# Layer-norm pipeline of the first chunk reworked: four statistics banks, a deeper matmul schedule, and one more peeled phase-1 chunk

A Trainium2 kernel in raw Bass, reviewed for correctness before it was run.

## The reference

~~~python
import numpy as np
import jax
import jax.numpy as jnp
def _softmax(x, axis=-1):
    return jax.nn.softmax(x, axis=axis)
def _gelu(x):
    return jax.nn.gelu(x, approximate=True)
def _silu(x):
    return jax.nn.silu(x)
def _sigmoid(x):
    return jax.nn.sigmoid(x)
def _layernorm(x, axis=-1, eps=1e-05):
    m = jnp.mean(x, axis=axis, keepdims=True)
    v = jnp.var(x, axis=axis, keepdims=True)
    return (x - m) / jnp.sqrt(v + eps)
def _scatter_add(tgt, idx, src, axis=0):
    return tgt.at[idx].add(src)
def _segment_sum(src, seg, n):
    return jax.ops.segment_sum(src, seg, n)
kernel_name = 'mk_adj_preln_d2_adj_r2_4e5a16'
def setup_inputs(seed: int=0):
    np.random.seed(seed)
    _w = jnp.asarray
    def _rec_inputs():
        import jax
        import jax.numpy as jnp
        _gk = jax.random.key(seed)
        x = -0.000929 + 1 * jax.random.normal(jax.random.fold_in(_gk, 1), (8192, 128), jnp.float32)
        _w = (1.0 + jnp.arange(8192, dtype=jnp.float32)) ** (-0.5)
        _w = _w / _w.mean()
        _pij = jnp.clip(0.000488281 * _w[:, None] * _w[None, :], 0.0, 1.0)
        _a = jax.random.uniform(jax.random.fold_in(_gk, 2), (8192, 8192)) < _pij
        _a = jnp.logical_or(_a, jnp.eye(8192, dtype=bool))
        _af = _a.astype(jnp.float32)
        _af = _af * jax.random.uniform(jax.random.fold_in(_gk, 3), (8192, 8192), jnp.float32, 0.05, 1)
        adj = _af
        return (x, adj)
    x, adj = _rec_inputs()
    def _L0_gnn_setup():
        import jax, jax.numpy as jnp
        import numpy as np
        CUTOFF = 0.5
        key = jax.random.key(seed)
        k_z, k_d, k_w, k_mu, k_sg = jax.random.split(key, 5)
        N, D_IN, D_OUT = (4096, 128, 128)
        z = jax.random.normal(k_z, (N, D_IN), dtype=jnp.float32)
        dist_matrix = jax.random.uniform(k_d, (N, N), dtype=jnp.float32)
        W = jax.random.normal(k_w, (D_IN, D_OUT), dtype=jnp.float32)
        B = jnp.zeros((D_OUT,), dtype=jnp.float32)
        mu = jax.random.normal(k_mu, (1,), dtype=jnp.float32)
        sigma = jax.random.normal(k_sg, (1,), dtype=jnp.float32)
        return {'z': z, 'dist_matrix': dist_matrix, 'W': W, 'B': B, 'mu': mu, 'sigma': sigma}
    _L0_gnn_all = _L0_gnn_setup()
    _L0_gnn_in = {k: v for k, v in _L0_gnn_all.items() if k in ('W', 'B', 'mu', 'sigma')}
    del _L0_gnn_all
    def _L1_gnn_setup():
        import jax, jax.numpy as jnp
        import numpy as np
        N = 4096
        C_IN = 128
        C_OUT = 128
        key = jax.random.key(seed)
        k1, k2, k3, k4 = jax.random.split(key, 4)
        x = jax.random.normal(k1, (N, C_IN), dtype=jnp.float32)
        adj = jax.random.uniform(k2, (N, N), dtype=jnp.float32)
        mask = jax.random.uniform(k3, (N, N), dtype=jnp.float32)
        W = jax.random.normal(k4, (C_OUT, C_IN), dtype=jnp.float32) * (1.0 / np.sqrt(C_IN))
        return {'x': x, 'adj': adj, 'mask': mask, 'W': W}
    _L1_gnn_all = _L1_gnn_setup()
    _L1_gnn_in = {k: v for k, v in _L1_gnn_all.items() if k in ('W',)}
    del _L1_gnn_all
    return {'x': x, 'adj': adj, 'L0_gnn_W': _L0_gnn_in['W'], 'L0_gnn_B': _L0_gnn_in['B'], 'L0_gnn_mu': _L0_gnn_in['mu'], 'L0_gnn_sigma': _L0_gnn_in['sigma'], 'L1_gnn_W': _L1_gnn_in['W']}
def reference(x, adj, L0_gnn_W, L0_gnn_B, L0_gnn_mu, L0_gnn_sigma, L1_gnn_W):
    import jax
    import jax.numpy as jnp
    def _L0_gnn_ref(z, dist_matrix, W, B, mu, sigma):
        import jax, jax.numpy as jnp
        import numpy as np
        CUTOFF = 0.5
        N = dist_matrix.shape[0]
        h = z @ W + B
        mask = (dist_matrix < CUTOFF) & ~jnp.eye(N, dtype=bool)
        r = jnp.where(mask, dist_matrix, 1.0)
        sens = jnp.exp(-(1.0 / r - 1.0 / mu[0]) ** 2 / (2.0 * sigma[0] ** 2))
        S = jnp.where(mask, sens, 0.0)
        return S @ h
    def _L1_gnn_ref(x, adj, mask, W):
        import jax, jax.numpy as jnp
        import numpy as np
        N = 4096
        C_IN = 128
        C_OUT = 128
        n = adj.shape[0]
        adj_eff = adj * mask + jnp.eye(n, dtype=adj.dtype)
        h = jnp.einsum('nc,oc->no', x, W)
        return jnp.matmul(adj_eff, h)
    h = jnp.maximum(_layernorm(x, axis=-1), 0.0)
    x = x + _L0_gnn_ref(h, adj, L0_gnn_W, L0_gnn_B, L0_gnn_mu, L0_gnn_sigma)
    h = jnp.maximum(_layernorm(x, axis=-1), 0.0)
    x = x + _L1_gnn_ref(h, adj, adj, L1_gnn_W)
    return x
_drawn_inputs = setup_inputs
def setup_inputs(seed=0):
    import zlib
    import numpy as np
    out = dict(_drawn_inputs(seed))
    spreads = {'L0_gnn_B': (0.0, 0.8)}
    factors = {'L0_gnn_W': 7.581}
    for name, (base, spread) in spreads.items():
        noise = np.random.default_rng([zlib.crc32(name.encode()), seed]).standard_normal(out[name].shape)
        drawn = base * np.exp(spread * noise) if base else spread * noise
        out[name] = jnp.asarray(drawn.astype(out[name].dtype))
    for name, factor in factors.items():
        out[name] = (out[name] * factor).astype(out[name].dtype)
    return out
~~~

## The kernel before

This version passed the check below.

~~~python
from contextlib import ExitStack
import concourse.bass as bass
from concourse import mybir
ALU = mybir.AluOpType
ACT = mybir.ActivationFunctionType
F32 = mybir.dt.float32
P = 128
D = 128
N = 8192
CHUNK = 512
NC = N // CHUNK
G = CHUNK // P
TILE = G * CHUNK
GROUP = 4
NG = NC // GROUP
A_RING = 4
S_RING = 8
Q_RING = 2
DIAG = CHUNK + P
LN_EPS = 1e-5
CUTOFF = 0.5
TINY = 2.0 ** -60
def order_of(s):
    with_l2, without = iter(range(GROUP * s)), iter(range(GROUP * s, NC))
    n = GROUP * s
    return [next(with_l2) if (i + 1) * n // NC > i * n // NC else next(without) for i in range(NC)]
ORDER = [order_of(s) for s in range(NG)]
L2_BASE = [sum(GROUP * GROUP * r for r in range(s)) for s in range(NG + 1)]
L2_RANK = [[sum(J < GROUP * s for J in ORDER[s][:i]) for i in range(NC + 1)] for s in range(NG)]
PH1 = NC * NC
PH2_N = [NC - GROUP * s for s in range(NG)]
PH2_BASE = [GROUP * sum(PH2_N[:s]) for s in range(NG)]
def l2_before(s, c, i):
    return L2_BASE[s] + (c - GROUP * s) * (GROUP * s) + L2_RANK[s][i]
def l2_before_back(s, c, i, back):
    if i >= back:
        return l2_before(s, c, i - back)
    if isinstance(c, int):
        return l2_before((c - 1) // GROUP, c - 1, i - back + NC) if c else 0
    return l2_before(s, c - 1, i - back + NC)
def ph2_before(s, c, k):
    return PH2_BASE[s] + (c - GROUP * s) * PH2_N[s] + k
def phase1_chunks(eng, body):
    for s in range(NG):
        if s:
            body(s, GROUP * s)
        with eng.Fori(GROUP * s + 1, GROUP * (s + 1)) as c:
            body(s, c)
def phase2_pairs(eng, body, pair0_apart=True, last_apart=False):
    for s in range(NG):
        lo, hi = GROUP * s, GROUP * (s + 1)
        if (s == 0 and pair0_apart) or (s == NG - 1 and last_apart):
            for c in range(lo, hi, 2):
                body(s, c)
        else:
            with eng.Fori(lo // 2, hi // 2) as half:
                body(s, half * 2)
def gnn_program(nc, xT, adjT, W0, B0, mu, sigma, W1T, outT):
    with ExitStack() as ctx:
        def sb(name, shape):
            return ctx.enter_context(nc.sbuf_tensor(name, shape, F32))
        def bank(name):
            return ctx.enter_context(nc.psum_tensor(name, [P, CHUNK], F32))
        def sem(name):
            return ctx.enter_context(nc.semaphore(name))
        acc_dram = nc.dram_tensor("acc_dram", [D, N], F32).ap()
        a_ring = sb("a_ring", [P, A_RING * TILE + CHUNK])
        s_ring = sb("s_ring", [P, S_RING * TILE + CHUNK])
        q_ring = sb("q_ring", [P, Q_RING * TILE])
        h1 = sb("h1", [P, NC * G, D])
        h2 = sb("h2", [P, NC * G, D])
        x_buf = [sb(f"x_buf{n}", [D, CHUNK]) for n in range(2)]
        centred_buf = [sb(f"centred_buf{n}", [D, CHUNK]) for n in range(3)]
        square_buf = [sb(f"square_buf{n}", [D, CHUNK]) for n in range(2)]
        rstd_buf = [sb(f"rstd_buf{n}", [D, CHUNK]) for n in range(2)]
        normed_buf = [sb(f"normed_buf{n}", [D, CHUNK]) for n in range(2)]
        acc_buf = square_buf[1]
        acc_in = rstd_buf
        out_buf = normed_buf
        bias_rows = sb("bias_rows", [P, D])
        w0 = sb("w0", [D, D])
        w1 = sb("w1", [D, D])
        mean_of = sb("mean_of", [D, D])
        eye_strip = sb("eye_strip", [P, (2 * GROUP - 1) * P])
        small = sb("small", [P, 16])
        mu_c, sigma_c, inv_mu, neg_2c, var2, inv_var2, neg_k, c_sq, exp_bias, tiny_c, eps_c = (
            small[:, n:n + 1] for n in range(11))
        p_l1 = bank("p_l1")
        p_l2 = [bank("p_l2a"), bank("p_l2b")]
        p_stat = [bank("p_stat0"), bank("p_stat1")]
        p_proj = [bank("p_proj0"), bank("p_proj1")]
        a_loaded = [sem(f"a_loaded{n}") for n in range(A_RING)]
        x_loaded = [sem("x_loaded0"), sem("x_loaded1")]
        weights_loaded = sem("weights_loaded")
        params_loaded = sem("params_loaded")
        param_step = sem("param_step")
        strip_zeroed = sem("strip_zeroed")
        strip_ready = sem("strip_ready")
        diag_marked = sem("diag_marked")
        premasked = sem("premasked")
        ln_done = sem("ln_done")
        recip_done = sem("recip_done")
        squared = sem("squared")
        sens_done = sem("sens_done")
        s_used = sem("s_used")
        q_ready = sem("q_ready")
        q_used = sem("q_used")
        x1_added = sem("x1_added")
        acc_added = sem("acc_added")
        acc_stored = sem("acc_stored")
        mean_done = sem("mean_done")
        centred = sem("centred")
        dev_squared = sem("dev_squared")
        var_done = sem("var_done")
        log_var_done = sem("log_var_done")
        rstd_done = sem("rstd_done")
        normed = sem("normed")
        projected = sem("projected")
        h_ready = sem("h_ready")
        sq2_ready = sem("sq2_ready")
        eye_added = sem("eye_added")
        final_done = sem("final_done")
        acc_loaded = [sem("acc_loaded0"), sem("acc_loaded1")]
        out_stored = [sem("out_stored0"), sem("out_stored1")]
        def a_tile(slot):
            return a_ring[:, slot * TILE:(slot + 1) * TILE]
        def s_tile(slot):
            return s_ring[:, slot * TILE:(slot + 1) * TILE]
        def q_tile(slot):
            return q_ring[:, slot * TILE:(slot + 1) * TILE]
        def diagonal(ring, slot):
            v = ring[:, slot * TILE:slot * TILE + G * DIAG]
            return v.rearrange("p (g n) -> p g n", g=G)[:, :, 0:P]
        def eye_if_diagonal(J, c, s):
            first = c * P + (GROUP - 1 - J) * P
            return eye_strip[:, bass.ds(first, P)].unsqueeze(1).to_broadcast([P, G, P])
        def adj_tile(c, J):
            return adjT[bass.ds(c * NC + J, 1), :, :].rearrange("t p n -> p (t n)")
        def columns(dram, c):
            return dram[:, bass.ds(c * CHUNK, CHUNK)]
        block = ctx.enter_context(nc.Block())
        @block.sync
        def _(sp):
            def load_tile(s, c, i):
                J, t = ORDER[s][i], c * NC + i
                if not (isinstance(c, int) and t < A_RING):
                    n = l2_before_back(s, c, i, A_RING - 1)
                    if not isinstance(n, int):
                        sp.compute_val(n)
                    sp.wait_ge(premasked, t - A_RING + 1)
                    if not (isinstance(n, int) and n == 0):
                        sp.wait_ge(q_ready, n)
                sp.dma_start(a_tile(i % A_RING), adj_tile(c, J)).then_inc(a_loaded[i % A_RING], 16)
            def load_x(n):
                if n >= 2:
                    sp.wait_ge(centred, n - 1)
                sp.dma_start(x_buf[n % 2][:, :], columns(xT, n)).then_inc(x_loaded[n % 2], 16)
            load_x(0)
            sp.dma_start(mu_c, mu.partition_broadcast(P)).then_inc(params_loaded, 16)
            sp.dma_start(sigma_c, sigma.partition_broadcast(P)).then_inc(params_loaded, 16)
            load_tile(0, 0, 0)
            sp.dma_start(w0[:, :], W0).then_inc(weights_loaded, 16)
            sp.dma_start(w1[:, :], W1T).then_inc(weights_loaded, 16)
            sp.dma_start(bias_rows[:, :], B0.partition_broadcast(P)).then_inc(weights_loaded, 16)
            load_x(1)
            for i in range(1, NC):
                load_tile(0, 0, i)
                if 2 <= i:
                    load_x(i)
            def chunk(s, c):
                for i in range(NC):
                    load_tile(s, c, i)
                    if i == 3:
                        sp.wait_ge(centred, c + NC - 1)
                        sp.dma_start(x_buf[0][:, :], columns(xT, c - 1)).then_inc(x_loaded[0], 16)
                    if i == 9:
                        sp.wait_ge(acc_added, c)
                        sp.dma_start(columns(acc_dram, c - 1), acc_buf[:, :]).then_inc(acc_stored, 16)
            phase1_chunks(sp, chunk)
            sp.wait_ge(centred, 2 * NC - 1)
            sp.dma_start(x_buf[0][:, :], columns(xT, NC - 1)).then_inc(x_loaded[0], 16)
            def load_tile2(s, c, k):
                n = ph2_before(s, c, k)
                if isinstance(n, int) and n < A_RING:
                    sp.wait_ge(premasked, PH1 + n - A_RING + 1)
                    sp.wait_ge(q_ready, l2_before(NG - 1, NC - 1, NC + n - A_RING + 1))
                else:
                    sp.wait_ge(sq2_ready, n - A_RING + 1)
                sp.dma_start(a_tile(k % A_RING), adj_tile(c, GROUP * s + k)).then_inc(
                    a_loaded[k % A_RING], 16)
            def pair(s, c0):
                for c in (c0, c0 + 1):
                    for k in range(PH2_N[s]):
                        load_tile2(s, c, k)
                        if isinstance(c, int) and c == 0 and k == 9:
                            sp.wait_ge(acc_added, NC)
                            sp.dma_start(columns(acc_dram, NC - 1), acc_buf[:, :]).then_inc(
                                acc_stored, 16)
            phase2_pairs(sp, pair)
        @block.tensor
        def _(pe):
            def l1(s, c, i):
                J, t = ORDER[s][i], c * NC + i
                if isinstance(c, int) and c == 0:
                    pe.wait_ge(h_ready, J + 1)
                elif i == 0:
                    pe.wait_ge(x1_added, c)
                pe.wait_ge(sens_done, t + 1)
                for g in range(G):
                    last = pe.matmul(p_l1[:, :], h1[:, J * G + g, :],
                                     s_tile(i % S_RING)[:, g * CHUNK:(g + 1) * CHUNK],
                                     start=(i == 0 and g == 0), stop=(i == NC - 1 and g == G - 1))
                last.then_inc(s_used, 1)
            def l2(s, c, i):
                J, r = ORDER[s][i], L2_RANK[s][i]
                if r == 0:
                    pe.wait_ge(acc_added, c)
                pe.wait_ge(h_ready, NC + J + 1)
                pe.wait_ge(q_ready, l2_before(s, c, i) + 1)
                for g in range(G):
                    last = pe.matmul(p_l2[0][:, :], h2[:, J * G + g, :],
                                     q_tile(r % Q_RING)[:, g * CHUNK:(g + 1) * CHUNK],
                                     start=(r == 0 and g == 0),
                                     stop=(r == GROUP * s - 1 and g == G - 1))
                last.then_inc(q_used, 1)
            def mean(n, b):
                if not (isinstance(n, int) and n < 2):
                    pe.wait_ge(rstd_done, n if b is None else n - 1)
                b = b or 0
                pe.matmul(p_stat[b][:, :], mean_of[:, :], x_buf[b][:, :], start=True,
                          stop=True).then_inc(mean_done, 1)
            def variance(n, b):
                pe.wait_ge(dev_squared, n + 1)
                pe.matmul(p_stat[b][:, :], mean_of[:, :], square_buf[b][:, :], start=True,
                          stop=True).then_inc(var_done, 1)
            def project(n, b, w, apart):
                pe.wait_ge(normed, n + 1)
                if not (isinstance(n, int) and n < 2):
                    pe.wait_ge(h_ready, n - 1 if apart else n)
                for g in range(G):
                    last = pe.matmul(p_proj[b][:, g * P:(g + 1) * P],
                                     normed_buf[b][:, g * P:(g + 1) * P], w[:, :],
                                     start=True, stop=True)
                last.then_inc(projected, 1)
            pe.wait_ge(param_step, 2)
            for m in range(NC):
                pe.wait_ge(x_loaded[m % 2], 16 * (m // 2 + 1))
                mean(m, m % 2)
                if m >= 3:
                    l1(0, 0, m - 3)
                variance(m, m % 2)
                if m == 2:
                    pe.wait_ge(weights_loaded, 48)
                if m >= 2:
                    project(m - 2, m % 2, w0, True)
            l1(0, 0, NC - 3)
            project(NC - 2, 0, w0, True)
            project(NC - 1, 1, w0, True)
            l1(0, 0, NC - 2)
            l1(0, 0, NC - 1)
            def chunk(s, c):
                for i in range(NC):
                    l1(s, c, i)
                    if i == 0:
                        mean(c + NC - 1, None)
                    if ORDER[s][i] < GROUP * s:
                        l2(s, c, i)
                    if i == 3:
                        variance(c + NC - 1, 0)
                    if i == 6:
                        project(c + NC - 1, 0, w1, False)
            phase1_chunks(pe, chunk)
            def l2_rest(s, c, par, k):
                J, n = GROUP * s + k, ph2_before(s, c, k)
                if isinstance(c, int) and c == 0:
                    pe.wait_ge(h_ready, NC + J + 1)
                if k < GROUP:
                    pe.wait_ge(eye_added, c * GROUP + k + 1)
                else:
                    pe.wait_ge(sq2_ready, n + 1)
                slot = (par * PH2_N[s] + k) % S_RING
                for g in range(G):
                    last = pe.matmul(p_l2[1 - par][:, :], h2[:, J * G + g, :],
                                     s_tile(slot)[:, g * CHUNK:(g + 1) * CHUNK],
                                     start=(k == 0 and g == 0),
                                     stop=(k == PH2_N[s] - 1 and g == G - 1))
                last.then_inc(s_used, 1)
            def pair(s, c0):
                for par in range(2):
                    c = c0 + par
                    if isinstance(c, int) and c == 1:
                        pe.wait_ge(acc_added, NC)
                    if not (isinstance(c, int) and c < 2):
                        pe.wait_ge(final_done, c - 1)
                    for k in range(PH2_N[s]):
                        if isinstance(c, int) and c == 0 and k == 0:
                            pe.wait_ge(x1_added, NC)
                            mean(2 * NC - 1, None)
                        l2_rest(s, c, par, k)
                        if isinstance(c, int) and c == 0:
                            if k == 1:
                                variance(2 * NC - 1, 0)
                            if k == 6:
                                project(2 * NC - 1, 0, w1, False)
            phase2_pairs(pe, pair)
        @block.vector
        def _(dve):
            steps = [0]
            def small_step(instruction):
                steps[0] += 1
                instruction.then_inc(param_step, 1)
                dve.wait_ge(param_step, steps[0])
            dve.memset(eye_strip[:, :], 0.0).then_inc(strip_zeroed, 1)
            small_step(dve.memset(tiny_c, TINY))
            small_step(dve.memset(mean_of[:, :], 1.0 / D))
            small_step(dve.memset(eps_c, LN_EPS))
            dve.wait_ge(params_loaded, 32)
            small_step(dve.reciprocal(inv_mu, mu_c))
            small_step(dve.tensor_scalar(neg_2c, inv_mu, -2.0, None, ALU.mult))
            small_step(dve.tensor_tensor(var2, sigma_c, sigma_c, ALU.mult))
            small_step(dve.tensor_scalar(var2, var2, 2.0, None, ALU.mult))
            small_step(dve.reciprocal(inv_var2, var2))
            small_step(dve.tensor_scalar(neg_k, inv_var2, -1.0, None, ALU.mult))
            small_step(dve.tensor_tensor(c_sq, inv_mu, inv_mu, ALU.mult))
            small_step(dve.tensor_tensor(exp_bias, c_sq, neg_k, ALU.mult))
            dve.wait_ge(strip_ready, 1)
            def premask(s, c, i):
                J, t = ORDER[s][i], c * NC + i
                dve.wait_ge(a_loaded[i % A_RING], 16 * (c * (NC // A_RING) + i // A_RING + 1))
                if GROUP * s <= J < GROUP * (s + 1):
                    d = diagonal(a_ring, i % A_RING)
                    dve.tensor_tensor(d, d, eye_if_diagonal(J, c, s), ALU.add).then_inc(diag_marked, 1)
                    dve.wait_ge(diag_marked, c * GROUP + J - GROUP * s + 1)
                if not (isinstance(c, int) and t < S_RING):
                    dve.wait_ge(s_used, t - S_RING + 1)
                dve.scalar_tensor_tensor(out=s_tile(i % S_RING), in0=a_tile(i % A_RING), scalar=CUTOFF,
                                         in1=a_tile(i % A_RING), op0=ALU.is_lt,
                                         op1=ALU.mult).then_inc(premasked, 1)
            def square(t, slot):
                dve.wait_ge(recip_done, t + 1)
                v = s_tile(slot)
                dve.scalar_tensor_tensor(out=v, in0=v, scalar=neg_2c, in1=v, op0=ALU.add,
                                         op1=ALU.mult).then_inc(squared, 1)
            def centre(n, b, cb):
                dve.wait_ge(mean_done, n + 1)
                dve.tensor_tensor(centred_buf[cb][:, :], x_buf[b][:, :], p_stat[b][:, :],
                                  ALU.subtract).then_inc(centred, 1)
            def norm_relu(n, b, cb, apart):
                dve.wait_ge(rstd_done, n + 1)
                if not (isinstance(n, int) and n < 2):
                    dve.wait_ge(projected, n - 1 if apart else n)
                dve.scalar_tensor_tensor(out=normed_buf[b][:, :], in0=centred_buf[cb][:, :], scalar=0.0,
                                         in1=rstd_buf[b][:, :], op0=ALU.max,
                                         op1=ALU.mult).then_inc(normed, 1)
            def keep_h1(n):
                dve.wait_ge(projected, n + 1)
                if n == 0:
                    dve.wait_ge(weights_loaded, 48)
                dve.tensor_tensor(h1[:, n * G:(n + 1) * G, :],
                                  p_proj[n % 2][:, :].rearrange("p (g n) -> p g n", g=G),
                                  bias_rows[:, :].unsqueeze(1).to_broadcast([P, G, D]),
                                  ALU.add).then_inc(h_ready, 1)
            def keep_h2(c):
                dve.wait_ge(projected, c + NC + 1)
                dve.tensor_copy(h2[:, bass.ds(c * G, G), :],
                                p_proj[0][:, :].rearrange("p (g n) -> p g n", g=G)).then_inc(h_ready, 1)
            def add_x1(c):
                dve.wait_ge(s_used, (c + 1) * NC)
                dve.wait_ge(x_loaded[0], 16 * (c + NC // 2 + 1))
                dve.tensor_tensor(x_buf[0][:, :], p_l1[:, :], x_buf[0][:, :],
                                  ALU.add).then_inc(x1_added, 1)
            def add_acc(s, c, l2_tiles):
                dve.wait_ge(x1_added, c + 1)
                if not (isinstance(c, int) and c == 0):
                    dve.wait_ge(acc_stored, 16 * c)
                if s == 0:
                    dve.tensor_copy(acc_buf[:, :], x_buf[0][:, :]).then_inc(acc_added, 1)
                else:
                    dve.wait_ge(q_used, l2_tiles)
                    dve.tensor_tensor(acc_buf[:, :], p_l2[0][:, :], x_buf[0][:, :],
                                      ALU.add).then_inc(acc_added, 1)
            for i in range(NC):
                premask(0, 0, i)
                centre(i, i % 2, i % 3)
                if i >= 2:
                    square(i - 2, (i - 2) % S_RING)
                    norm_relu(i - 2, i % 2, (i - 2) % 3, True)
                if i >= 3:
                    keep_h1(i - 3)
            norm_relu(NC - 2, 0, (NC - 2) % 3, True)
            keep_h1(NC - 3)
            norm_relu(NC - 1, 1, (NC - 1) % 3, True)
            keep_h1(NC - 2)
            keep_h1(NC - 1)
            def chunk(s, c):
                before = (c - 1) // GROUP if isinstance(c, int) else s
                for i in range(NC):
                    premask(s, c, i)
                    if i == 3:
                        add_x1(c - 1)
                    square(c * NC + i - 2, (i - 2) % S_RING)
                    if i == 4:
                        add_acc(before, c - 1, l2_before(s, c, 0))
                    if i == 5:
                        centre(c + NC - 1, 0, 0)
                    if i == 9:
                        norm_relu(c + NC - 1, 0, 0, False)
                    if i == 11:
                        keep_h2(c - 1)
            phase1_chunks(dve, chunk)
            square(PH1 - 2, (NC - 2) % S_RING)
            square(PH1 - 1, (NC - 1) % S_RING)
            add_x1(NC - 1)
            add_acc(NG - 1, NC - 1, L2_BASE[NG])
            centre(2 * NC - 1, 0, 0)
            norm_relu(2 * NC - 1, 0, 0, False)
            keep_h2(NC - 1)
            def finish(s, c, c0, par):
                dve.wait_ge(s_used, PH1 + ph2_before(s, c, PH2_N[s]))
                dve.wait_ge(acc_loaded[par], 8 * c0 + 16)
                if not (isinstance(c0, int) and c0 == 0):
                    dve.wait_ge(out_stored[par], 8 * c0)
                dve.tensor_tensor(out_buf[par][:, :], p_l2[1 - par][:, :], acc_in[par][:, :],
                                  ALU.add).then_inc(final_done, 1)
            def pair(s, c0):
                for par in range(2):
                    finish(s, c0 + par, c0, par)
            phase2_pairs(dve, pair)
        @block.scalar
        def _(act):
            act.preload_act_table_set("natural_log_exp_and_others")
            act.wait_ge(param_step, 3)
            def log(c, i):
                act.wait_ge(premasked, c * NC + i + 1)
                v = s_tile(i % S_RING)
                act.activation(v, v, ACT.Ln, bias=tiny_c).then_inc(ln_done, 1)
            def reciprocal(t, slot):
                act.wait_ge(ln_done, t + 1)
                v = s_tile(slot)
                act.activation(v, v, ACT.Exp, scale=-1.0).then_inc(recip_done, 1)
            def sensitivity(t, slot):
                act.wait_ge(squared, t + 1)
                v = s_tile(slot)
                act.activation(v, v, ACT.Exp, bias=exp_bias, scale=neg_k).then_inc(sens_done, 1)
            def rstd(n, b, apart):
                act.wait_ge(var_done, n + 1)
                if not (isinstance(n, int) and n < 2):
                    act.wait_ge(normed, n - 1 if apart else n)
                act.activation(rstd_buf[b][:, :], p_stat[b][:, :], ACT.Ln,
                               bias=eps_c).then_inc(log_var_done, 1)
                act.wait_ge(log_var_done, n + 1)
                act.activation(rstd_buf[b][:, :], rstd_buf[b][:, :], ACT.Exp,
                               scale=-0.5).then_inc(rstd_done, 1)
            for i in range(NC):
                log(0, i)
                if i >= 1:
                    reciprocal(i - 1, (i - 1) % S_RING)
                    rstd(i - 1, (i - 1) % 2, True)
                if i == 2:
                    act.wait_ge(param_step, 11)
                if i >= 2:
                    sensitivity(i - 2, (i - 2) % S_RING)
            rstd(NC - 1, 1, True)
            def chunk(s, c):
                for i in range(NC):
                    log(c, i)
                    reciprocal(c * NC + i - 1, (i - 1) % S_RING)
                    sensitivity(c * NC + i - 2, (i - 2) % S_RING)
                    if i == 8:
                        rstd(c + NC - 1, 0, False)
            phase1_chunks(act, chunk)
            reciprocal(PH1 - 1, (NC - 1) % S_RING)
            sensitivity(PH1 - 2, (NC - 2) % S_RING)
            sensitivity(PH1 - 1, (NC - 1) % S_RING)
            def pair(s, c0):
                for par in range(2):
                    c = c0 + par
                    for k in range(PH2_N[s]):
                        n = ph2_before(s, c, k)
                        slot = (par * PH2_N[s] + k) % S_RING
                        act.wait_ge(a_loaded[k % A_RING],
                                    16 * (PH1 // A_RING + 1 + k // A_RING)
                                    + (16 // A_RING) * (PH2_BASE[s] + (c - GROUP * s) * PH2_N[s]))
                        act.wait_ge(s_used, PH1 + n - S_RING + 1)
                        act.activation(s_tile(slot), a_tile(k % A_RING),
                                       ACT.Square).then_inc(sq2_ready, 1)
                        if isinstance(c, int) and c == 0 and k == 7:
                            rstd(2 * NC - 1, 0, False)
            phase2_pairs(act, pair)
        @block.gpsimd
        def _(pool):
            pool.wait_ge(strip_zeroed, 1)
            eye = eye_strip[:, (GROUP - 1) * P:GROUP * P]
            pool.affine_select(out=eye, in_=eye, compare_op=ALU.not_equal, fill=1.0, base=0,
                               pattern=[[-1, P]], channel_multiplier=1).then_inc(strip_ready, 1)
            def square_deviation(n, b, cb, apart):
                pool.wait_ge(centred, n + 1)
                if not (isinstance(n, int) and n < 2):
                    pool.wait_ge(var_done, n - 1 if apart else n)
                pool.tensor_tensor(square_buf[b][:, :], centred_buf[cb][:, :], centred_buf[cb][:, :],
                                   ALU.mult).then_inc(dev_squared, 1)
            for n in range(NC):
                square_deviation(n, n % 2, n % 3, True)
            def square_adj(s, c, i):
                n, r = l2_before(s, c, i), L2_RANK[s][i]
                pool.wait_ge(a_loaded[i % A_RING], 16 * (c * (NC // A_RING) + i // A_RING + 1))
                if not (isinstance(n, int) and n < Q_RING):
                    pool.wait_ge(q_used, n - Q_RING + 1)
                a = a_tile(i % A_RING)
                pool.tensor_tensor(q_tile(r % Q_RING), a, a, ALU.mult).then_inc(q_ready, 1)
            def chunk(s, c):
                for i in range(NC):
                    if i == 6:
                        square_deviation(c + NC - 1, 0, 0, False)
                    if ORDER[s][i] < GROUP * s:
                        square_adj(s, c, i)
            phase1_chunks(pool, chunk)
            def load_acc(c, par, finished):
                pool.wait_ge(acc_stored, 16 * (c + 1))
                if finished is not None:
                    pool.wait_ge(final_done, finished)
                pool.dma_start(acc_in[par][:, :], columns(acc_dram, c)).then_inc(acc_loaded[par], 16)
            def store_out(c, par):
                pool.wait_ge(final_done, c + 1)
                pool.dma_start(columns(outT, c), out_buf[par][:, :]).then_inc(out_stored[par], 16)
            def add_eye(s, c, par):
                for k in range(GROUP):
                    if isinstance(c, int) and c == 0 and k == 2:
                        square_deviation(2 * NC - 1, 0, 0, False)
                    pool.wait_ge(sq2_ready, ph2_before(s, c, k) + 1)
                    d = diagonal(s_ring, (par * PH2_N[s] + k) % S_RING)
                    pool.tensor_tensor(d, d, eye_if_diagonal(GROUP * s + k, c, s),
                                       ALU.add).then_inc(eye_added, 1)
            def pair(s, c0):
                for par in range(2):
                    c = c0 + par
                    add_eye(s, c, par)
                    if isinstance(c, int) and c == 0:
                        pool.wait_ge(normed, 2 * NC)
                        load_acc(0, 0, None)
                        load_acc(1, 1, None)
                        continue
                    store_out(c - 1, 1 - par)
                    if not (isinstance(c, int) and c == NC - 1):
                        load_acc(c + 1, 1 - par, c)
            phase2_pairs(pool, pair, last_apart=True)
            store_out(NC - 1, 1)
            for par in range(2):
                pool.wait_ge(out_stored[par], 16 * (NC // 2))
def kernel(x, adj, L0_gnn_W, L0_gnn_B, L0_gnn_mu, L0_gnn_sigma, L1_gnn_W):
    import numpy as np
    import concourse.bacc as bacc
    from concourse.bass_utils import run_bass_kernel_spmd
    tiles = np.asarray(adj).reshape(NC, CHUNK, NC, G, P).transpose(0, 2, 4, 3, 1)
    arrays = {
        "xT": np.ascontiguousarray(np.asarray(x).T),
        "adjT": np.ascontiguousarray(tiles).reshape(NC * NC, P, TILE),
        "W0": np.ascontiguousarray(L0_gnn_W),
        "B0": np.ascontiguousarray(L0_gnn_B),
        "mu": np.ascontiguousarray(L0_gnn_mu),
        "sigma": np.ascontiguousarray(L0_gnn_sigma),
        "W1T": np.ascontiguousarray(np.asarray(L1_gnn_W).T),
    }
    nc = bacc.Bacc("TRN2", target_bir_lowering=False, num_devices=1)
    args = [nc.dram_tensor(name, a.shape, mybir.dt.from_np(a.dtype), kind="ExternalInput").ap()
            for name, a in arrays.items()]
    outT = nc.dram_tensor("outT", (D, N), F32, kind="ExternalOutput").ap()
    gnn_program(nc, *args, outT)
    r = run_bass_kernel_spmd(nc, [arrays], core_ids=[0])
    return np.ascontiguousarray(r.results[0]["outT"].T)
~~~

## The change

The change loosens the prologue that normalises and projects all 16 column chunks while the first adjacency chunk streams. The mean of chunk m+1 is issued before the variance of chunk m. Statistics rotate over four PSUM banks, one of them borrowed from the phase-2 accumulator, and projection and aggregation trail further behind, so TensorE stalls less on the other engines. Chunk 1 of phase 1 is also emitted straight-line instead of inside the loop.

~~~diff
--- before.py
+++ after.py
@@ -41,11 +41,11 @@
 def ph2_before(s, c, k):
     return PH2_BASE[s] + (c - GROUP * s) * PH2_N[s] + k
 def phase1_chunks(eng, body):
     for s in range(NG):
-        if s:
-            body(s, GROUP * s)
-        with eng.Fori(GROUP * s + 1, GROUP * (s + 1)) as c:
+        first = max(1, GROUP * s)
+        body(s, first)
+        with eng.Fori(first + 1, GROUP * (s + 1)) as c:
             body(s, c)
 def phase2_pairs(eng, body, pair0_apart=True, last_apart=False):
     for s in range(NG):
         lo, hi = GROUP * s, GROUP * (s + 1)
@@ -86,9 +86,9 @@
         mu_c, sigma_c, inv_mu, neg_2c, var2, inv_var2, neg_k, c_sq, exp_bias, tiny_c, eps_c = (
             small[:, n:n + 1] for n in range(11))
         p_l1 = bank("p_l1")
         p_l2 = [bank("p_l2a"), bank("p_l2b")]
-        p_stat = [bank("p_stat0"), bank("p_stat1")]
+        p_stat = [bank("p_stat0"), bank("p_stat1"), bank("p_stat2"), p_l2[1]]
         p_proj = [bank("p_proj0"), bank("p_proj1")]
         a_loaded = [sem(f"a_loaded{n}") for n in range(A_RING)]
         x_loaded = [sem("x_loaded0"), sem("x_loaded1")]
         weights_loaded = sem("weights_loaded")
@@ -223,16 +223,21 @@
                                      start=(r == 0 and g == 0),
                                      stop=(r == GROUP * s - 1 and g == G - 1))
                 last.then_inc(q_used, 1)
             def mean(n, b):
-                if not (isinstance(n, int) and n < 2):
-                    pe.wait_ge(rstd_done, n if b is None else n - 1)
+                if b is None:
+                    pe.wait_ge(rstd_done, n)
+                elif n >= 4:
+                    pe.wait_ge(rstd_done, n - 3)
+                if b is not None:
+                    pe.wait_ge(x_loaded[b], 16 * (n // 2 + 1))
+                sb_ = 0 if b is None else n % 4
                 b = b or 0
-                pe.matmul(p_stat[b][:, :], mean_of[:, :], x_buf[b][:, :], start=True,
+                pe.matmul(p_stat[sb_][:, :], mean_of[:, :], x_buf[b][:, :], start=True,
                           stop=True).then_inc(mean_done, 1)
-            def variance(n, b):
+            def variance(n, b, stat):
                 pe.wait_ge(dev_squared, n + 1)
-                pe.matmul(p_stat[b][:, :], mean_of[:, :], square_buf[b][:, :], start=True,
+                pe.matmul(p_stat[stat][:, :], mean_of[:, :], square_buf[b][:, :], start=True,
                           stop=True).then_inc(var_done, 1)
             def project(n, b, w, apart):
                 pe.wait_ge(normed, n + 1)
                 if not (isinstance(n, int) and n < 2):
@@ -242,32 +247,31 @@
                                      normed_buf[b][:, g * P:(g + 1) * P], w[:, :],
                                      start=True, stop=True)
                 last.then_inc(projected, 1)
             pe.wait_ge(param_step, 2)
-            for m in range(NC):
-                pe.wait_ge(x_loaded[m % 2], 16 * (m // 2 + 1))
-                mean(m, m % 2)
+            mean(0, 0)
+            for m in range(NC + 3):
+                if m + 1 < NC:
+                    mean(m + 1, (m + 1) % 2)
+                if m >= 5:
+                    l1(0, 0, m - 5)
+                if m < NC:
+                    variance(m, m % 2, m % 4)
+                if m == 3:
+                    pe.wait_ge(weights_loaded, 48)
                 if m >= 3:
-                    l1(0, 0, m - 3)
-                variance(m, m % 2)
-                if m == 2:
-                    pe.wait_ge(weights_loaded, 48)
-                if m >= 2:
-                    project(m - 2, m % 2, w0, True)
-            l1(0, 0, NC - 3)
-            project(NC - 2, 0, w0, True)
-            project(NC - 1, 1, w0, True)
-            l1(0, 0, NC - 2)
-            l1(0, 0, NC - 1)
+                    project(m - 3, (m - 3) % 2, w0, True)
+            for i in (NC - 2, NC - 1):
+                l1(0, 0, i)
             def chunk(s, c):
                 for i in range(NC):
                     l1(s, c, i)
                     if i == 0:
                         mean(c + NC - 1, None)
                     if ORDER[s][i] < GROUP * s:
                         l2(s, c, i)
                     if i == 3:
-                        variance(c + NC - 1, 0)
+                        variance(c + NC - 1, 0, 0)
                     if i == 6:
                         project(c + NC - 1, 0, w1, False)
             phase1_chunks(pe, chunk)
             def l2_rest(s, c, par, k):
@@ -298,9 +302,9 @@
                             mean(2 * NC - 1, None)
                         l2_rest(s, c, par, k)
                         if isinstance(c, int) and c == 0:
                             if k == 1:
-                                variance(2 * NC - 1, 0)
+                                variance(2 * NC - 1, 0, 0)
                             if k == 6:
                                 project(2 * NC - 1, 0, w1, False)
             phase2_pairs(pe, pair)
         @block.vector
@@ -340,11 +344,13 @@
                 dve.wait_ge(recip_done, t + 1)
                 v = s_tile(slot)
                 dve.scalar_tensor_tensor(out=v, in0=v, scalar=neg_2c, in1=v, op0=ALU.add,
                                          op1=ALU.mult).then_inc(squared, 1)
-            def centre(n, b, cb):
+            def centre(n, b, cb, stat):
+                if isinstance(n, int) and 3 <= n < NC:
+                    dve.wait_ge(normed, n - 2)
                 dve.wait_ge(mean_done, n + 1)
-                dve.tensor_tensor(centred_buf[cb][:, :], x_buf[b][:, :], p_stat[b][:, :],
+                dve.tensor_tensor(centred_buf[cb][:, :], x_buf[b][:, :], p_stat[stat][:, :],
                                   ALU.subtract).then_inc(centred, 1)
             def norm_relu(n, b, cb, apart):
                 dve.wait_ge(rstd_done, n + 1)
                 if not (isinstance(n, int) and n < 2):
@@ -380,17 +386,17 @@
                     dve.tensor_tensor(acc_buf[:, :], p_l2[0][:, :], x_buf[0][:, :],
                                       ALU.add).then_inc(acc_added, 1)
             for i in range(NC):
                 premask(0, 0, i)
-                centre(i, i % 2, i % 3)
+                centre(i, i % 2, i % 3, i % 4)
                 if i >= 2:
                     square(i - 2, (i - 2) % S_RING)
                     norm_relu(i - 2, i % 2, (i - 2) % 3, True)
-                if i >= 3:
-                    keep_h1(i - 3)
-            norm_relu(NC - 2, 0, (NC - 2) % 3, True)
-            keep_h1(NC - 3)
-            norm_relu(NC - 1, 1, (NC - 1) % 3, True)
+                if i >= 4:
+                    keep_h1(i - 4)
+            for n in (NC - 2, NC - 1):
+                norm_relu(n, n % 2, n % 3, True)
+                keep_h1(n - 2)
             keep_h1(NC - 2)
             keep_h1(NC - 1)
             def chunk(s, c):
                 before = (c - 1) // GROUP if isinstance(c, int) else s
@@ -401,9 +407,9 @@
                     square(c * NC + i - 2, (i - 2) % S_RING)
                     if i == 4:
                         add_acc(before, c - 1, l2_before(s, c, 0))
                     if i == 5:
-                        centre(c + NC - 1, 0, 0)
+                        centre(c + NC - 1, 0, 0, 0)
                     if i == 9:
                         norm_relu(c + NC - 1, 0, 0, False)
                     if i == 11:
                         keep_h2(c - 1)
@@ -411,9 +417,9 @@
             square(PH1 - 2, (NC - 2) % S_RING)
             square(PH1 - 1, (NC - 1) % S_RING)
             add_x1(NC - 1)
             add_acc(NG - 1, NC - 1, L2_BASE[NG])
-            centre(2 * NC - 1, 0, 0)
+            centre(2 * NC - 1, 0, 0, 0)
             norm_relu(2 * NC - 1, 0, 0, False)
             keep_h2(NC - 1)
             def finish(s, c, c0, par):
                 dve.wait_ge(s_used, PH1 + ph2_before(s, c, PH2_N[s]))
@@ -441,34 +447,34 @@
             def sensitivity(t, slot):
                 act.wait_ge(squared, t + 1)
                 v = s_tile(slot)
                 act.activation(v, v, ACT.Exp, bias=exp_bias, scale=neg_k).then_inc(sens_done, 1)
-            def rstd(n, b, apart):
+            def rstd(n, b, stat, apart):
                 act.wait_ge(var_done, n + 1)
                 if not (isinstance(n, int) and n < 2):
                     act.wait_ge(normed, n - 1 if apart else n)
-                act.activation(rstd_buf[b][:, :], p_stat[b][:, :], ACT.Ln,
+                act.activation(rstd_buf[b][:, :], p_stat[stat][:, :], ACT.Ln,
                                bias=eps_c).then_inc(log_var_done, 1)
                 act.wait_ge(log_var_done, n + 1)
                 act.activation(rstd_buf[b][:, :], rstd_buf[b][:, :], ACT.Exp,
                                scale=-0.5).then_inc(rstd_done, 1)
             for i in range(NC):
                 log(0, i)
                 if i >= 1:
                     reciprocal(i - 1, (i - 1) % S_RING)
-                    rstd(i - 1, (i - 1) % 2, True)
+                    rstd(i - 1, (i - 1) % 2, (i - 1) % 4, True)
                 if i == 2:
                     act.wait_ge(param_step, 11)
                 if i >= 2:
                     sensitivity(i - 2, (i - 2) % S_RING)
-            rstd(NC - 1, 1, True)
+            rstd(NC - 1, 1, 3, True)
             def chunk(s, c):
                 for i in range(NC):
                     log(c, i)
                     reciprocal(c * NC + i - 1, (i - 1) % S_RING)
                     sensitivity(c * NC + i - 2, (i - 2) % S_RING)
                     if i == 8:
-                        rstd(c + NC - 1, 0, False)
+                        rstd(c + NC - 1, 0, 0, False)
             phase1_chunks(act, chunk)
             reciprocal(PH1 - 1, (NC - 1) % S_RING)
             sensitivity(PH1 - 2, (NC - 2) % S_RING)
             sensitivity(PH1 - 1, (NC - 1) % S_RING)
@@ -484,9 +490,9 @@
                         act.wait_ge(s_used, PH1 + n - S_RING + 1)
                         act.activation(s_tile(slot), a_tile(k % A_RING),
                                        ACT.Square).then_inc(sq2_ready, 1)
                         if isinstance(c, int) and c == 0 and k == 7:
-                            rstd(2 * NC - 1, 0, False)
+                            rstd(2 * NC - 1, 0, 0, False)
             phase2_pairs(act, pair)
         @block.gpsimd
         def _(pool):
             pool.wait_ge(strip_zeroed, 1)
~~~

## The check

The check is the build for the chip, then a run in the instruction-level simulator with its race detector on. The run must end, and the outputs must be finite and agree with the reference within bounds. The ways it can end:

A. it passes
B. a data race: two accesses to the same memory (SBUF, PSUM or DRAM) that nothing orders, a PSUM bank conflict among them
C. a semaphore race: a wait that different increments can meet, or an increment or clear that is not ordered with a wait and can change what the wait sees
D. deadlock or hang: instructions wait on each other for ever, whether the build finds the cycle, the simulator stops, or the run times out
E. NaN or inf turns up in an output or on the way
F. wrong values: finite, but they differ from the reference by more than the check allows
G. a read of memory that was never written or still holds another tile's data, or an access out of bounds
H. the build refuses the kernel: no space, an operand or instruction that the hardware rules do not allow, or a check of the builder such as low-precision accumulation
I. the chip stops the program with an error

## The review, before the run

**PSUM space.** The banks are `p_l1`, two `p_l2`, three `p_stat` and two `p_proj`. That is eight tensors of 512 fp32, exactly the eight 2 KiB banks the Trainium skill's PSUM page gives. It fits with nothing spare.

**`p_stat[n % 4]`.** `mean(n)` writes, `centre(n)` reads, `variance(n)` writes and `rstd(n)` reads.
- Variance follows centre through `dev_squared` and `centred`.
- Reuse by `mean(n)` waits `rstd_done >= n - 3`, which means `rstd(n-4)` has finished. The off-by-one is right.
- The indices agree at every call: `m % 4`, `i % 4`, `(i - 1) % 4`, and 3 for chunk 15.
- Later chunks use bank 0 only, after `rstd_done >= n` with n >= 16.

**Borrowed bank `p_l2[1]`.** Its last prologue reader is `rstd(15)`. Phase-1 `l2` uses only `p_l2[0]`. `l2_rest` first writes `p_l2[1]` at c = 0 of phase 2, long after PE waited `rstd_done >= 16`. Its first matmul has `start=True` over the whole bank.

**`x_buf`.** `mean` now carries `x_loaded[b] >= 16 * (n // 2 + 1)`. `load_x(n)` waits `centred >= n - 1`, so `centre(n-2)` and `mean(n-2)` have finished reading. Each semaphore has one load in flight.

**`centred_buf`, three deep.** `mean(n)` running ahead no longer implies that `norm_relu(n-3)` is done. The added `dve.wait_ge(normed, n - 2)` covers exactly that read. Pool's read is ordered through `dev_squared`, `var_done` and `rstd_done`. For n = 16, `project(15)` waits `normed >= 16` and precedes `mean(16)` on PE.

**Other buffers.**
- `square_buf`: Pool waits `var_done >= n - 1`.
- `rstd_buf`: ACT waits `normed >= n - 1`.
- `normed_buf`: DVE waits `projected >= n - 1`.
- `p_proj`: PE waits `h_ready >= n - 1`.
- `acc_buf` aliases `square_buf[1]`. `add_x1(0)` waits `s_used >= 16`, and `variance(15)` comes earlier on PE.

**Deadlock: the place deserving the least trust.** At DVE trip i, `norm_relu(i-2)` waits for `project(i-4)`, now at PE trip i-1.
- PE reaches it through `mean(i)`, which needs `centre(i-2)` for its load and `rstd(i-4)`.
- `l1(i-6)` needs `keep_h1(i-6)` from DVE trip i-2.
- `variance(i-1)` needs `centre(i-1)`.
- `project(i-4)` needs `norm_relu(i-4)` and `keep_h1(i-6)`.
- All of these come earlier on DVE, so no cycle forms.

`centre(i)` needs `mean(i)` at PE trip i-1, so trip i-2 must be complete: `l1(i-7)`, `variance(i-2)`, `project(i-5)`. These are also available. `premask(i)` needs `l1(i-8)` at PE trip i-3, whose `keep_h1(i-8)` ran at DVE trip i-4. The eight S slots therefore suffice for the later l1.

**Start.** `mean(0)` to `mean(3)` need no `rstd_done`. `mean(4)` needs `rstd(0)`, which needs `variance(0)`. `project(0)` at m = 3 follows `weights_loaded >= 48`.

**Tail.**
- PE trips 16, 17 and 18 run l1 11, 12, 13 and project 13, 14, 15.
- DVE runs norm 14, keep 12, norm 15, keep 13, keep 14, keep 15.
- `norm_relu(15)` needs `project(13)`, whose trip needs `keep_h1(11)` from DVE trip 15.
- `project(15)` follows `l1(13)`, which needs `keep_h1(13)`, already issued.
- `l1(14)` and `l1(15)` get their sensitivities from the ACT and DVE chunk-1 code, as before.

**Counts.** There are 16 means, variances and projections. l1 runs 14 times in the loop plus two after it. `keep_h1` runs 12 times in the loop, twice in the tail loop, and twice after it.

**Peeled c = 1.** All five engines share `phase1_chunks`, which covers 1, 2–3, then 4, 5–7 and so on, with no chunk lost or repeated.
- With integer c = 1, `l2_before_back` gives 0 and `before` is 0.
- `add_acc` for chunk 0 skips a wait that was for 0 anyway.
- `add_x1(0)` waits `x_loaded[0] >= 144`, which is nine loads.
- `eye_if_diagonal` starts at 128 to 512 in a strip of 896 columns.

**Numerics and operands.** The arithmetic, shapes and dtypes are unchanged.

A 92%, B 3%, C 1%, D 2%, E 0.3%, F 0.7%, G 0.4%, H 0.5%, I 0.1%.

Forecast: A.

## The result

The version passed the check.

## An earlier try

An earlier version of this change failed with a data race:

~~~text
RaceCondition: Single-core race (core 0)
WRITE(centred_buf1) without proper synchronization with prior op READ(centred_buf1) which is DVE instruction #28, but this WRITE is only synchronized with DVE instructions through #24.
Prior Instruction I-4070 : DVE TensorScalarPtr wait:S[rstd_done]>=2 out=[dt.float32@normed_buf1_set:[[512, 128], [1, 512]]] in=[dt.float32@centred_buf1_set:[[512, 128], [1, 512]], 0, dt.float32@rstd_buf1_set:[[512, 128], [1, 512]]] op0=AluOpType.max reverse0=False op1=AluOpType.mult reverse1=False apply_transpose=False is_tensor_scalar_addr=False is_scalar_tensor_tensor=True is_tensor_tensor_scan=False negate_second_output=False  update:S[normed]++1
Current Instruction I-4074 : DVE TensorTensor wait:S[mean_done]>=5 out=[dt.float32@centred_buf1_set:[[512, 128], [1, 512]]] in=[dt.float32@x_buf0_set:[[512, 128], [1, 512]], dt.float32@p_stat0_set:[[512, 128], [1, 512]]] op=AluOpType.subtract  update:S[centred]++1
~~~

From that version to this one:

~~~diff
--- before.py
+++ after.py
@@ -346,6 +346,8 @@
                 dve.scalar_tensor_tensor(out=v, in0=v, scalar=neg_2c, in1=v, op0=ALU.add,
                                          op1=ALU.mult).then_inc(squared, 1)
             def centre(n, b, cb, stat):
+                if isinstance(n, int) and 3 <= n < NC:
+                    dve.wait_ge(normed, n - 2)
                 dve.wait_ge(mean_done, n + 1)
                 dve.tensor_tensor(centred_buf[cb][:, :], x_buf[b][:, :], p_stat[stat][:, :],
                                   ALU.subtract).then_inc(centred, 1)
~~~

## Which parts matter

Each of these was run through the same check:

- the change without its part at lines 45 to 90 (from `if s:`) of the kernel before: was refused by the build ("IndexError: list index out of range /   line 574, in kernel: gnn_program(nc, *args, outT) /   line 200, in gnn_program: @block.tensor")

## Why

**`centred_buf`, three slots, decided by the earlier try.** `centre(n)` overwrites the slot that `norm_relu(n-3)` reads. Both run on the vector engine, and program order alone does not satisfy the race detector.

In the kernel before, the order came by way of TensorE. `mean(m)` in trip m followed `project(m-3)` from trip m-1, and `project` holds `pe.wait_ge(normed, n + 1)`. So `mean_done >= n + 1` already meant that `norm_relu(n-3)` had finished.

The new schedule issues `mean(m + 1, (m + 1) % 2)` in trip m, while `project` trails at `m - 3`. `mean(n)` now follows only `project(n-5)`, so the implied order is gone.

The race report matches this. Counted from one, the vector engine issues 12 setup instructions, 3 in each of trips 0 and 1, 5 in trip 2 and 5 in trip 3. #24 is the diagonal add of trip 3, known complete through `diag_marked`. #28 is `norm_relu(1)`. The racing write waits `mean_done>=5`, so it is `centre(4)`, writing `centred_buf1`.

The added `dve.wait_ge(normed, n - 2)` asks for 2 at n = 4, which is `norm_relu(1)`. It is the only difference between the failing and the passing version.

The threshold has no slack on either side. `normed >= n - 2` is met by `norm_relu(n-3)` in trip n-1, before the waiter in code order. `n - 1` would need `norm_relu(n-2)`, which stands after `centre(n)` in the same trip, so the engine would wait on itself. `n - 3` would leave the race open. Neither was run.

The guard stops at `n < NC`. For n = 16, `project(15)` waits `normed >= 16` and precedes `mean(16)` on TensorE.

**Statistics banks.** `mean(n)` reuses bank `n % 4`, last read by `rstd(n-4)`. `pe.wait_ge(rstd_done, n - 3)` is exactly that read. One less would let the matmul write the bank under ScalarE's read (not run).

Bank 3 is `p_l2[1]`. Its last use in the prologue is `rstd(15)`. TensorE waits `rstd_done >= 16` before `mean(16)`, and `l2_rest` comes much later. Of the two `p_l2` banks, the phase-1 `l2` writes only `p_l2[0]`.

**`x_buf`.** The load wait moved inside `mean`. `load_x(n)` still waits `centred >= n - 1`, so both earlier readers are done.

**No cycle from the later `l1` and `project`.** On the vector engine, `norm_relu(i-2)` in trip i waits for `project(i-4)`, which is in TensorE trip i-1. That project and what precedes it in its trip need, from the vector engine, `centre(i-1)`, `keep_h1(i-6)`, `norm_relu(i-4)` and, through `sens_done`, `square(i-6)`, all earlier in vector code.

`premask(i)` needs `l1(i-8)`, in TensorE trip i-3. Its `keep_h1(i-8)` stands in vector trip i-4, so eight S slots suffice.

**What the evidence does not settle.** The left-out run removed the `phase1_chunks` edit and the longer `p_stat` list together. It stopped with an `IndexError` in the tensor block, as a two-entry list indexed by `n % 4` would. That shows the list is needed and says nothing about the peeled chunk. No timing is shown, so whether the schedule is faster is open.

## On a chip

The Trainium skill's PSUM page says that two engines on one bank and quadrant at once raise an error, and the four statistics banks are handed between TensorE, VectorE and ScalarE. The simulator's race detector reported nothing on those handovers, but no chip run is shown. Any gain in speed rests on nothing shown.

## The review in hindsight

The forecast was right. The step that decided it was the `centred_buf` paragraph: "`mean(n)` running ahead no longer implies that `norm_relu(n-3)` is done", closed by the added `normed` wait that "covers exactly that read". The earlier try failed at that very pair for want of that very line.

The review named deadlock as the place deserving the least trust, and worked that out with trip numbers that hold. The shown evidence puts the nearest danger at `centred_buf` instead, which the review treated briefly. It did not spell out how the old order had come through `project`, nor test whether the new wait's producer stands earlier on the same engine; it does, one trip before.

## What to carry to other kernels

When one engine is allowed to run further ahead, list every buffer whose reuse was ordered only by that engine's old place in the queue. Recompute for each what the remaining waits imply. A reuse that they no longer order needs its own wait (or, within one engine, an explicit drain), even when its last reader and next writer are on the same engine: here the detector reported such a pair as a race. Where the wait's producer is on the same engine as the wait, check also that it comes earlier in that engine's code.
